# A change to a kernel

A Trainium2 kernel in raw Bass. Each change is traced through the code before it is run; then its result is given, and at the end why.

## The inputs

From the reference program:

~~~python
kernel_name = 'mk_prb_d2_jaxref_r8_5f08c1'
~~~

The reference program's inputs, by name, type and shape:

~~~text
L0_attn_x: float32 [1, 2048, 256]
L0_attn_Wqk: float32 [256, 256]
L0_attn_bqk: float32 [256]
L0_attn_Wv: float32 [256, 256]
L0_attn_bv: float32 [256]
L0_attn_Wu: float32 [256, 256]
L0_attn_bu: float32 [256]
L0_attn_Wo: float32 [256, 256]
L0_attn_bo: float32 [256]
L0_attn_ln_g: float32 [256]
L0_attn_ln_b: float32 [256]
L0_ffn_router_weight: float32 [8, 256]
L0_ffn_sh_gate: float32 [1024, 256]
L0_ffn_sh_up: float32 [1024, 256]
L0_ffn_sh_down: float32 [256, 1024]
L0_ffn_r_gate: float32 [128, 256]
L0_ffn_r_up: float32 [128, 256]
L0_ffn_r_down: float32 [256, 128]
L1_attn_W_q: float32 [256, 256]
L1_attn_W_dkv: float32 [64, 256]
L1_attn_W_uk: float32 [256, 64]
L1_attn_W_uv: float32 [256, 64]
L1_attn_W_o_w: float32 [256, 256]
L1_attn_W_o_b: float32 [256]
L1_ffn_gate_w: float32 [704, 256]
L1_ffn_up_w: float32 [704, 256]
L1_ffn_down_w: float32 [256, 704]
L1_ffn_gate_s: float32 [704]
L1_ffn_up_s: float32 [704]
L1_ffn_down_s: float32 [256]
~~~

## The kernel

This version passes the check below. Parts that the changes do not touch are left out, as marked.

~~~python
from contextlib import ExitStack
import concourse.bass as bass
from concourse import mybir
F32 = mybir.dt.float32
F32R = mybir.dt.float32r
BF16 = mybir.dt.bfloat16
ALU = mybir.AluOpType
ACT = mybir.ActivationFunctionType
AX_X = mybir.AxisListType.X
P = 128
T = 2048
D = 256
HEADS = 16
DH = D // HEADS
BLK = 512
NB = T // BLK
TPB = BLK // P
KD = D // P
INTER = 1024
MS = INTER // P
M0 = MS + 1
NR = 8
LAT = 64
M1 = 6
EPS = 1e-5
PAIRS = HEADS // 2
STACK = 3 * DH
QK_SCALE = 1.0 / DH ** 0.5
HI, LO = 0, 1
PASSES = ((HI, HI), (HI, LO), (LO, HI))
NEG = -1e30
LEAD, LAG = 12, 2
NSTK = 3
RAW1 = KD * 512 + KD * 264 + KD * D + 2 * KD * M0 * P + M0 * D
RAW2 = KD * D + KD * 2 * LAT + 2 * D + 2 * KD * M1 * P + M1 * D + KD * D
def tally(plan, signals):
    count, table = {}, {}
    for step in plan:
        for name, n in signals[step[0]]:
            count[name] = count.get(name, 0) + n
            table[name, step] = count[name]
    return table
def stage1_plan():
    plan = [("ln", 0), ("w", 0), ("w", 1), ("T", 0, 0), ("T", 0, 1), ("wp", 2), ("proj", 0), ("w", 3), ("proj", 1),
            ("proj", 2), ("w", 4), ("proj", 3), ("w", 5), ("xb", 0)]
    for b in range(NB):
# ... lines 47 to 54 left out
        plan += [("ffn", b, MS), ("comb", b), ("kv", b)]
        if b + 1 < NB:
            plan.append(("T", b + 1, 1))
        plan += [("down", TPB * b + i) for i in range(TPB)]
    return plan
SIGNALS1 = {
    "w": [("w_hi", 1), ("w_lo", 1)],
    "wp": [("w_hi", 1), ("wp_lo", 1)],
    "ln": [("stats", TPB), ("aggr", TPB), ("vareps", 1), ("rstd", 1), ("ln_done", TPB)],
    "xb": [("xb_done", 1)],
    "T": [("T_done", 1), ("T_hi", 1), ("T_lo", 1)],
    "proj": [("proj_done", 1), ("z_done", 2), ("top_done", 1), ("zrelu", 1), ("act_z", 2), ("q_done", 1), ("zt", 1), ("quv", 2)],
    "ffn": [("gu_done", 1), ("tanh_done", 1), ("w_done", 1), ("h_raw", 1), ("h_hi", 1), ("h_lo", 1)],
    "kv": [("kv_done", 1)],
    "comb": [("gap", 1), ("egap", 1), ("comb_step", 3)],
    "down": [("down_done", 1), ("routed", 1), ("res_done", 1)],
}
def stage2_plan():
    def a(b):
        return [[("qT", b, 0)], [("qT", b, 1)], [("out", b, 0)], [("out", b, 1)], [("oT", b, 0)], [("oT", b, 1)],
                [("wo", b, 0)], [("wo", b, 1), ("ln2", b), ("xb2", b)], [], [("xT", b, 0), ("xT", b, 1)]]
    plan = [("w2", 0), ("kvx",)] + [s for piece in a(0)[:2] for s in piece]
    rest = [("w2d",), ("w2", 1), ("w2", 2), ("w2", 3), ("w2", 4), ("w2p", 5), ("w2", 6), ("w2p", 7)]
    for piece in a(0)[2:]:
        plan += piece + rest[:1]
        rest = rest[1:]
    plan += rest
    for b in range(NB):
        own = [[("q", b, 0), ("q", b, 1), ("st", b, 0)], [("c", b)], [("f1", b, 0)], [("k", b, 0), ("k", b, 1), ("st", b, 1)],
               [("v", b, 0), ("v", b, 1)], [("f1", b, 1)], [("f1", b, 2)], [("f1", b, 3)], [("f1", b, 4)], [("f1", b, 5)],
               [("d1", b, 0), ("d1", b, 1)]]
        other = a(b + 1) if b + 1 < NB else []
        for k, piece in enumerate(own):
            plan += piece
            if k < len(other):
                plan += other[k]
    return plan
SIGNALS2 = {
    "w2": [("w2_hi", 1), ("w2_lo", 1)],
    "w2p": [("w2_hi", 1), ("w2p_lo", 1)],
    "w2d": [("scaled", 3)],
    "kvx": [("kv_raw", 1), ("kv_hi", 1), ("kv_lo", 1)],
    "qT": [("T2_done", 1), ("T2_hi", 1), ("T2_lo", 1)],
    "oT": [("T2_done", 1), ("T2_hi", 1), ("T2_lo", 1)],
    "xT": [("T2_done", 1), ("T2_hi", 1), ("T2_lo", 1)],
    "out": [("nat_done", 1), ("o_stats", 2), ("o_aggr", 2), ("o_eps", 1), ("o_rstd", 1), ("o_norm", 1),
            ("o_gate", 3), ("nat_free", 1)],
    "wo": [("nat_done", 1), ("nat_free", 1)],
    "ln2": [("stats2", TPB), ("aggr2", TPB), ("vareps2", 1), ("rstd2", 1), ("ln2_done", TPB)],
    "xb2": [("xb2_done", 1)],
    "q": [("col_done", 1), ("col_hi", 1), ("col_lo", 1)],
    "k": [("col_done", 1), ("col_hi", 1), ("col_lo", 1)],
    "c": [("col_done", 1), ("col_hi", 1), ("col_lo", 1)],
    "v": [("nat_done", 1), ("nat_free", 1)],
    "f1": [("gu2_done", 1), ("tanh2_done", 1), ("w2_done", 1), ("h2_raw", 1), ("h2_hi", 1), ("h2_lo", 1)],
    "st": [("staged", 16 * 6)],
    "d1": [("nat_done", 1), ("nat_free", 1)],
}
def stage3_plan():
    steps = [(j, p) for j in range(NB) for p in range(PAIRS)]
    maxima, ends, begins, turn = [], [], [], []
    for s in steps:
        begins.append(len(maxima) + 1)
        maxima.append(("ld", *s))
        for n, unit in enumerate((i, c, e) for i in range(TPB) for c in range(s[0] + 1) for e in range(2)):
# ... lines 120 to 126 left out
    plan, done, products, extras = [], 0, [], []
    for n, s in enumerate(steps):
        count = TPB * (s[0] + 1)
# ... lines 130 to 167 left out
def build(nc, A, out):
    plan1, plan2, plan3 = stage1_plan(), stage2_plan(), stage3_plan()
    at1, at2, at3 = tally(plan1, SIGNALS1), tally(plan2, SIGNALS2), tally(plan3, SIGNALS3)
    def before(plan, step, kinds, n=1):
        where = plan.index(step)
        for s in reversed(plan[:where]):
            if s[0] in kinds:
                n -= 1
                if n == 0:
                    return s
        return None
    ctx = ExitStack()
    with ctx:
        def sb(name, shape, dt=F32, scope=ctx):
            return scope.enter_context(nc.sbuf_tensor(name, shape, dt))
        x = sb("x_res", [P, T // P, D])
        ident = sb("ident", [P, P])
        mvar = sb("mvar", [P, 3, TPB, 2])
        stat = sb("stat", [P, 3, TPB, 6])
        rstd = sb("rstd_c", [P, 3, TPB])
        veps = sb("veps_c", [P, 3, TPB])
# ... lines 189 to 191 left out
        un = sb("un", [P, T // P, D], F32, s12)
        wo0 = sb("wo0", [P, 2, KD, D], F32R, s12)
        lng = sb("lng", [P, D], F32, s12)
        lnb = sb("lnb", [P, D], F32, s12)
# ... lines 196 to 240 left out
        on = sb("on", [P, TPB, D], F32, s2)
# ... lines 242 to 257 left out
        cxT = sb("cxT", [P, 2, 2 * P], F32, s23)
        rden = sb("rden", [P, 2, 2, 4], F32, s23)
        cx = sb("cx", [P, 2, TPB, D], F32, s23)
        fT = sb("fT", [P, 2, KD, P], F32R, s23)
        yo = sb("yo", [P, 2, D], F32, s23)
        s23.close()
        s12.close()
        bank = [ctx.enter_context(nc.psum_tensor(f"bank{i}", [P, 512], F32)) for i in range(4)]
        pairA = ctx.enter_context(nc.psum_tensor("pairA", [P, 2, 512], F32))
        pairB = ctx.enter_context(nc.psum_tensor("pairB", [P, 2, 512], F32))
        gu = [pairA, pairB]
        scr_q = nc.dram_tensor("scr_q", [HEADS, STACK + 1, T], F32, kind="Internal").ap()
        scr_k = nc.dram_tensor("scr_k", [HEADS, STACK + 1, T], F32, kind="Internal").ap()
        names = {n for sig in (SIGNALS1, SIGNALS2, SIGNALS3) for v in sig.values() for n, _ in v}
        names |= {"x_first", "x_rest", "z_bias_in", "qv_in", "gate_up_in", "down_in", "const_in", "mhalf_set",
                  "raw2_in", "vec2_in", "ones_set", "ones_stored", "vv_set", "cmask_in", "ln_halved", "ident_in", "slot_zero"}
        names |= {f"stack_in{i}" for i in range(NSTK)} | {f"{n}{i}" for n in ("m_row", "fin_stored") for i in range(2)}
        S = {n: ctx.enter_context(nc.semaphore(n)) for n in sorted(names)}
        def wait1(eng, name, step):
            eng.wait_ge(S[name], at1[name, step])
        def wait2(eng, name, step):
            eng.wait_ge(S[name], at2[name, step])
        def wait3(eng, name, step):
            eng.wait_ge(S[name], at3[name, step])
        def wait_stacks(eng, j, p):
            s = j * PAIRS + p
            eng.wait_ge(S[f"stack_in{s % NSTK}"], 64 * (s // NSTK + 1))
        def wait_row(eng, s):
            eng.wait_ge(S[f"m_row{s % 2}"], 32 * (s // 2 + 1))
        def last(plan, kinds):
            return before(plan + [("end",)], ("end",), kinds)
        def stage1_over(eng):
            for name, kinds in (("down_done", "down"), ("kv_done", "kv"), ("res_done", "down"), ("h_hi", "ffn"),
                                ("h_lo", "ffn"), ("act_z", "proj"), ("quv", "proj"), ("q_done", "proj"), ("egap", "comb")):
                wait1(eng, name, last(plan1, (kinds,)))
        def stage2_over(eng):
            for name, kinds in (("nat_done", "d1"), ("nat_free", "d1"), ("col_lo", "k"), ("T2_hi", "xT"), ("T2_lo", "xT"),
                                ("h2_hi", "f1"), ("h2_lo", "f1"), ("o_gate", "out"), ("staged", "st")):
                wait2(eng, name, last(plan2, (kinds,)))
        def product(pe, out, lhsT, rhs, n, start=True, stop=True):
            steps = [(k, a, b) for k in range(n) for a, b in PASSES]
            for i, (k, a, b) in enumerate(steps):
                mm = pe.matmul(out, lhsT(a, k), rhs(b, k), start=start and i == 0, stop=stop and i == len(steps) - 1)
            return mm
        def tiles(i, w=P):
            return slice(i * w, (i + 1) * w)
        def landing(raw, shapes):
            at, views = 0, []
            for k, n in shapes:
                views.append(raw[:, at:at + k * n].rearrange("p (k n) -> p k n", k=k))
                at += k * n
            return views
# ... lines 310 to 315 left out
        raw2v = landing(raw2, [(KD, D), (KD, 2 * LAT), (1, D), (1, D), (KD, M1 * P), (KD, M1 * P), (M1, D), (KD, D)])
        source2 = ["w_q1", "w_c1", "w_k1", "w_v1", "w_gate1", "w_up1", "w_down1", "w_o1"]
        def halves2(i):
            if i in (2, 3):
                return raw2v[i][0:LAT, 0, :], split2[i][:, HI, :], split2[i][:, LO, :]
            return raw2v[i], split2[i][:, HI], split2[i][:, LO]
# ... lines 322 to 324 left out
        def _(sp):
            x_v = A["x"].rearrange("(n p) d -> p n d", p=P)
            sp.dma_start(x[:, 0:TPB, :], x_v[:, 0:TPB, :]).then_inc(S["x_first"], 16)
            for i in range(6):
                sp.dma_start(raw1v[i], A[source1[i]].rearrange("(k p) n -> p k n", p=P)).then_inc(S[arrived1[i][0]], 16)
                if i == 0:
                    sp.dma_start(ident[:], A["ident"]).then_inc(S["ident_in"], 16)
                if i == 1:
                    sp.dma_start(bias_z[:], A["bias_z"].partition_broadcast(P)).then_inc(S["z_bias_in"], 16)
            sp.dma_start(x[:, TPB:, :], x_v[:, TPB:, :]).then_inc(S["x_rest"], 16)
            sp.dma_start(bo0[:], A["b_o"].partition_broadcast(P)).then_inc(S["x_rest"], 16)
            sp.dma_start(lng[:], A["ln_g"].partition_broadcast(P)).then_inc(S["const_in"], 16)
            sp.dma_start(lnb[:], A["ln_b"].partition_broadcast(P)).then_inc(S["const_in"], 16)
            sp.dma_start(bdmask[:], A["head_mask"]).then_inc(S["const_in"], 16)
            stage1_over(sp)
            for i in range(8):
                if i in (2, 3):
                    sp.dma_start(raw2v[i][0:LAT, 0, :], A[source2[i]]).then_inc(S["raw2_in"], 16)
                else:
                    sp.dma_start(raw2v[i], A[source2[i]].rearrange("(k p) n -> p k n", p=P)).then_inc(S["raw2_in"], 16)
            sp.dma_start(gs1[:], A["gate_s1"]).then_inc(S["vec2_in"], 16)
            sp.dma_start(us1[:], A["up_s1"]).then_inc(S["vec2_in"], 16)
            sp.dma_start(ds1[:], A["down_s1"].partition_broadcast(P)).then_inc(S["vec2_in"], 16)
            sp.dma_start(bo1[:], A["b_o1"].partition_broadcast(P)).then_inc(S["vec2_in"], 16)
            sp.wait_ge(S["ones_set"], 2)
            for c in range(T // P):
                sp.dma_start(scr_k[:, STACK, tiles(c)], ones_row[:, 1, :]).then_inc(S["ones_stored"], 16)
                sp.dma_start(scr_q[:, STACK, tiles(c)], ones_row[:, 0, :]).then_inc(S["ones_stored"], 16)
            for step in plan2:
                if step[0] == "st":
# ... lines 355 to 361 left out
            stage2_over(sp)
            sp.wait_ge(S["ones_stored"], 2 * 16 * (T // P))
            sp.dma_start(cmask[:], A["causal"]).then_inc(S["cmask_in"], 16)
            out_v = out.rearrange("(n p) d -> p n d", p=P)
            for step in plan3:
                if step[0] == "ld":
                    _, j, p = step
                    s = j * PAIRS + p
                    if s < NSTK:
                        sp.wait_ge(S["slot_zero"], 2 * (s + 1))
                    else:
                        jj, pp = divmod(s - NSTK, PAIRS)
# ... lines 374 to 393 left out
        def _(pe):
            def turn(psum, src, i):
                return pe.transpose(psum, src, ident[:])
            pe.wait_ge(S["ident_in"], 16)
            for step in plan1:
                kind = step[0]
# ... lines 400 to 408 left out
                elif kind == "proj":
# ... lines 410 to 419 left out
                    product(pe, bank_n[0][:], lhs, lambda a, k: wqv[:, a, k, :], KD)
                    product(pe, bank_n[1][:, 0:264], lhs, lambda a, k: wur[:, a, k, :], KD).then_inc(S["proj_done"], 1)
                elif kind == "ffn":
                    _, b, m = step
# ... lines 424 to 430 left out
                    product(pe, gu[f % 2][:, 0, :], lambda a, k: wg[:, a, k, tiles(m)], rhs, KD)
                    product(pe, gu[f % 2][:, 1, :], lambda a, k: wup[:, a, k, tiles(m)], rhs, KD).then_inc(S["gu_done"], 1)
                elif kind == "kv":
                    b = step[1]
# ... lines 435 to 456 left out
            for step in plan2:
                kind = step[0]
                if kind in ("qT", "oT", "xT"):
# ... lines 460 to 463 left out
                    if kind == "oT":
                        wait2(pe, "o_gate", ("out", b, 1))
                    if kind == "xT":
                        wait2(pe, "ln2_done", ("ln2", b))
                    for i in range(TPB):
                        src = qn[:, TPB * b + i, tiles(k)] if kind == "qT" else on[:, i, tiles(k)]
                        mm = turn(bank_T[:, tiles(i)], src, i)
                    mm.then_inc(S["T2_done"], 1)
                elif kind in ("out", "wo", "v", "d1"):
# ... lines 473 to 475 left out
                    if u >= 2:
                        pe.wait_ge(S["nat_free"], u - 1)
                    if kind == "out":
                        wait2(pe, "kv_lo", ("kvx",))
                        wait2(pe, "T2_lo", ("qT", b, 1))
                    if kind == "wo":
                        wait2(pe, "T2_lo", ("oT", b, 1))
                        wait1(pe, "w_lo", ("w", 5))
                    if kind == "v":
                        wait2(pe, "col_lo", ("c", b))
                        wait2(pe, "w2_lo", ("w2", 3))
                    if kind == "d1":
                        wait2(pe, "h2_lo", ("f1", b, M1 - 1))
                        wait2(pe, "w2_lo", ("w2", 6))
                    for t in range(2):
                        i = 2 * pair + t
# ... lines 492 to 501 left out
                        else:
                            mm = product(pe, o[:, tiles(t, D)], lambda a, m: hT2[:, a, m, tiles(i)],
                                         lambda a, m: wd1[:, a, m, :], M1)
                    mm.then_inc(S["nat_done"], 1)
                elif kind in ("q", "c", "k"):
                    b = step[1]
# ... lines 508 to 510 left out
                    else:
                        wait2(pe, "kv_raw", ("kvx",))
                    rhs = lambda a, k: xT2[:, a, k, :]
                    if kind == "q":
                        wait2(pe, "T2_lo", ("xT", b, 1))
                        wait2(pe, "w2_lo", ("w2", 0))
                        mm = product(pe, bank[0][:], lambda a, k: wq1[:, a, k, tiles(step[2])], rhs, KD)
                    elif kind == "c":
                        wait2(pe, "w2_lo", ("w2", 1))
                        mm = product(pe, bank[0][:], lambda a, k: wc1[:, a, k, :], rhs, KD)
                    else:
                        wait2(pe, "col_lo", ("c", b))
                        wait2(pe, "w2_lo", ("w2", 2))
                        mm = product(pe, bank[0][:], lambda a, k: wk1[:, a, tiles(step[2])],
                                     lambda a, k: cT[0:LAT, a, :], 1)
                    mm.then_inc(S["col_done"], 1)
                elif kind == "f1":
                    _, b, m = step
                    f = b * M1 + m
                    if f == 0:
                        wait2(pe, "w2_lo", ("w2", 4))
                        wait2(pe, "w2p_lo", ("w2p", 5))
                    if f >= 2:
                        wait2(pe, "h2_raw", ("f1", *divmod(f - 2, M1)))
                    rhs = lambda a, k: xT2[:, a, k, :]
                    product(pe, gu[f % 2][:, 0, :], lambda a, k: wg1[:, a, k, tiles(m)], rhs, KD)
                    product(pe, gu[f % 2][:, 1, :], lambda a, k: wu1[:, a, k, tiles(m)], rhs, KD)\
                        .then_inc(S["gu2_done"], 1)
            stage2_over(pe)
            wait2(pe, "w2p_lo", ("w2p", 7))
            def misc_free(step):
                prev = before(plan3, step, ("mt", "ct", "fa", "fb"))
                if prev:
                    wait3(pe, {"mt": "m_neg", "ct": "cx_norm", "fa": "fin_lo", "fb": "fin_sum"}[prev[0]], prev)
            units = scores = 0
            for step in plan3:
# ... lines 547 to 575 left out
                elif kind == "pv":
# ... lines 577 to 579 left out
                    off = max(0, kt - TPB * j) * P
                    wait3(pe, "p_masked" if own[0] == "sxd" else "p_exp", own)
                    if kt == 0 and (j or p):
                        wait3(pe, "cx_out", before(plan3, step, ("cx",)))
# ... lines 584 to 612 left out
        def _(act):
# ... lines 614 to 643 left out
                        wait1(act, "wp_lo", ("wp", 2))
                    if b:
                        wait1(act, "down_done", ("down", TPB * b - 1))
                    act.activation(hT1[:, HI, m, :], hr1[:, f % 2, :], ACT.Copy).then_inc(S["h_hi"], 1)
                elif kind == "comb":
                    b = step[1]
                    wait1(act, "gap", step)
                    act.activation(gate[:, 1, tiles(b, TPB)], gate[:, 0, tiles(b, TPB)], ACT.Exp).then_inc(S["egap"], 1)
            stage1_over(act)
            act.wait_ge(S["raw2_in"], 16 * 8)
            for step in plan2:
                kind = step[0]
                if kind in ("w2", "w2p"):
                    raw, hi, lo = halves2(step[1])
                    if step[1] == 6:
                        wait2(act, "scaled", ("w2d",))
                    act.activation(hi, raw, ACT.Copy).then_inc(S["w2_hi"], 1)
                elif kind == "kvx":
                    wait2(act, "kv_raw", step)
                    act.activation(kvb[:, HI], kvr[:], ACT.Copy).then_inc(S["kv_hi"], 1)
                elif kind in ("qT", "oT", "xT"):
                    _, b, k = step
                    wait2(act, "T2_done", step)
                    to = xT2 if kind == "xT" else qT2
                    act.activation(to[:, HI, k, :], bank_T[:], ACT.Copy).then_inc(S["T2_hi"], 1)
                elif kind in ("q", "k"):
                    _, b, hf = step
                    wait2(act, "col_done", step)
                    prev = before(plan2, step, ("st",))
                    if prev:
                        wait2(act, "staged", prev)
                    elif hf == 0:
                        wait2(act, "w2_lo", ("w2", 6))
                        wait2(act, "w2p_lo", ("w2p", 7))
                    act.activation(qks[:, HI, hf, :], bank[0][:], ACT.Copy).then_inc(S["col_hi"], 1)
                elif kind == "c":
                    wait2(act, "col_done", step)
                    act.activation(cT[0:LAT, HI, :], bank[0][0:LAT, :], ACT.Copy).then_inc(S["col_hi"], 1)
                elif kind == "f1":
                    _, b, m = step
                    f = b * M1 + m
                    wait2(act, "gu2_done", step)
                    if f == 0:
                        wait2(act, "scaled", ("w2d",))
                    if f >= 2:
                        wait2(act, "h2_raw", ("f1", *divmod(f - 2, M1)))
                    act.activation(tg2[:, f % 2, :], gu[f % 2][:, 0, :], ACT.Tanh, scale=gs1[:, m:m + 1])\
                        .then_inc(S["tanh2_done"], 1)
                    wait2(act, "h2_raw", step)
                    if b:
                        wait2(act, "nat_done", ("d1", b - 1, 1))
                    act.activation(hT2[:, HI, m, :], hr2[:, f % 2, :], ACT.Copy).then_inc(S["h2_hi"], 1)
            stage2_over(act)
            for step in plan3:
                kind = step[0]
                if kind == "mt":
                    _, j, p = step
                    s = j * PAIRS + p
                    wait3(act, "m_turned", step)
                    if s >= 2:
                        wait_row(act, s - 2)
                    act.activation(mT[:, s % 2, :], bank[1][0:2 * TPB, 0:P], ACT.Copy, scale=-1.0)\
                        .then_inc(S["m_neg"], 1)
                elif kind in ("sx", "sxd"):
                    _, j, p, kt = step
# ... lines 709 to 731 left out
        def _(dve):
            def normalise(which, source, to, count, sems, waits):
                stats, aggr, eps, rs, done = sems
                for i in range(count):
                    dve.bn_stats(stat[:, which, i, :], source(i)).then_inc(S[stats], 1)
                dve.wait_ge(S[stats], waits[stats])
                for i in range(count):
                    dve.bn_aggr(mvar[:, which, i, :], stat[:, which, i, :]).then_inc(S[aggr], 1)
                dve.wait_ge(S[aggr], waits[aggr])
                dve.tensor_scalar(veps[:, which, 0:count], mvar[:, which, 0:count, 1], EPS, None, ALU.add)\
                    .then_inc(S[eps], 1)
                dve.wait_ge(S[rs], waits[rs])
                for i in range(count):
                    dve.tensor_scalar(to(i), source(i), mvar[:, which, i, 0:1], rstd[:, which, i:i + 1],
                                      ALU.subtract, ALU.mult).then_inc(S[done[i]], 1)
            def low(out, raw, hi, sem, scale=1.0):
                if scale == 1.0:
                    dve.tensor_tensor(out, raw, hi, ALU.subtract).then_inc(S[sem], 1)
                else:
                    dve.scalar_tensor_tensor(out, raw, scale, hi, ALU.mult, ALU.subtract).then_inc(S[sem], 1)
            for step in plan1:
                kind = step[0]
                if kind == "ln":
                    b = step[1]
                    if b == 0:
                        dve.wait_ge(S["x_first"], 16)
                    else:
                        dve.wait_ge(S["x_rest"], 32)
                        wait1(dve, "T_done", ("T", b - 1, 1))
                        wait1(dve, "ln_done", ("ln", b - 1))
                    normalise(0, lambda i: x[:, TPB * b + i, :], lambda i: xn1[:, i, :], TPB,
                              ("stats", "aggr", "vareps", "rstd", ["ln_done"] * TPB),
                              {n: at1[n, step] for n in ("stats", "aggr", "rstd")})
                elif kind == "w":
                    i = step[1]
# ... lines 767 to 772 left out
                elif kind == "proj":
# ... lines 774 to 777 left out
                    if n >= 2:
                        wait1(dve, "quv", ("proj", n - 2))
                        wait1(dve, "q_done", ("proj", n - 2))
                    dve.tensor_tensor(z[:, n % 2, 0:512], bank_n[0][:], bias_z[:, 0:512], ALU.add).then_inc(S["z_done"], 1)
                    dve.tensor_tensor(z[:, n % 2, 512:776], bank_n[1][:, 0:264], bias_z[:, 512:776], ALU.add)\
                        .then_inc(S["z_done"], 1)
# ... lines 784 to 791 left out
                elif kind == "ffn":
# ... lines 793 to 795 left out
                    dve.scalar_tensor_tensor(tg1[:, f % 2, :], tg1[:, f % 2, :], 1.0, gu[f % 2][:, 0, :],
                                             ALU.add, ALU.mult).then_inc(S["w_done"], 1)
                    if f >= 2:
                        wait1(dve, "h_lo", ("ffn", *divmod(f - 2, M0)))
# ... lines 800 to 802 left out
                elif kind == "comb":
                    b = step[1]
                    sl = tiles(b, TPB)
                    wait1(dve, "top_done", ("proj", TPB * b + TPB - 1))
                    dve.tensor_tensor(gate[:, 0, sl], top[:, sl, 1], top[:, sl, 0], ALU.subtract).then_inc(S["gap"], 1)
                    wait1(dve, "egap", step)
                    c0 = at1["comb_step", step] - 3
                    dve.tensor_scalar(gate[:, 2, sl], gate[:, 1, sl], 1.0, None, ALU.add).then_inc(S["comb_step"], 1)
                    dve.wait_ge(S["comb_step"], c0 + 1)
                    dve.reciprocal(gate[:, 2, sl], gate[:, 2, sl]).then_inc(S["comb_step"], 1)
                    dve.wait_ge(S["comb_step"], c0 + 2)
                    dve.scalar_tensor_tensor(gate[:, 3, sl], gate[:, 1, sl], 1.0, gate[:, 2, sl], ALU.add, ALU.mult)\
                        .then_inc(S["comb_step"], 1)
                elif kind == "down":
# ... lines 817 to 820 left out
                    wait1(dve, "xb_done", ("xb", b))
                    o = bank_n[n % 2]
                    dve.scalar_tensor_tensor(x[:, n, :], o[:, D:], gate[:, 3, n:n + 1], x[:, n, :], ALU.mult, ALU.add)\
                        .then_inc(S["routed"], 1)
                    wait1(dve, "routed", step)
                    dve.tensor_tensor(x[:, n, :], o[:, 0:D], x[:, n, :], ALU.add).then_inc(S["res_done"], 1)
            stage1_over(dve)
            dve.wait_ge(S["raw2_in"], 16 * 8)
            dve.wait_ge(S["const_in"], 16 * 3)
            for step in plan2:
                kind = step[0]
                if kind == "w2":
                    raw, hi, lo = halves2(step[1])
                    wait2(dve, "w2_hi", step)
                    low(lo, raw, hi, "w2_lo")
                elif kind == "w2d":
                    dve.wait_ge(S["vec2_in"], 16 * 4)
                    s0 = at2["scaled", step] - 3
                    dve.tensor_tensor(gus1[:], gs1[:], us1[:], ALU.mult).then_inc(S["scaled"], 1)
                    dve.wait_ge(S["scaled"], s0 + 1)
                    dve.tensor_scalar(gs1[:], gs1[:], 0.5, None, ALU.mult).then_inc(S["scaled"], 1)
                    for_all = ds1[:].unsqueeze(1).broadcast_to([P, M1, D])
                    dve.scalar_tensor_tensor(raw2v[6], raw2v[6], 0.5, for_all, ALU.mult, ALU.mult).then_inc(S["scaled"], 1)
                elif kind == "kvx":
                    for_both = bdmask[:].unsqueeze(1).broadcast_to([P, 2, P])
                    kv = bank_kv[:, 0:D].rearrange("p (h e) -> p h e", h=2)
                    dve.tensor_tensor(kvr[:], kv, for_both, ALU.mult).then_inc(S["kv_raw"], 1)
                    wait2(dve, "kv_hi", step)
                    wait2(dve, "kv_raw", step)
                    low(kvb[:, LO], kvr[:], kvb[:, HI], "kv_lo")
                    dve.tensor_scalar(lng[:], lng[:], 0.5, None, ALU.mult).then_inc(S["ln_halved"], 1)
                    dve.tensor_scalar(lnb[:], lnb[:], 0.5, None, ALU.mult).then_inc(S["ln_halved"], 1)
                elif kind in ("qT", "oT", "xT"):
                    _, b, k = step
                    to = xT2 if kind == "xT" else qT2
                    wait2(dve, "T2_hi", step)
                    low(to[:, LO, k, :], bank_T[:], to[:, HI, k, :], "T2_lo")
                elif kind == "out":
                    _, b, pair = step
                    o = bank_n[(at2["nat_done", step] - 1) % 2]
                    wait2(dve, "nat_done", step)
                    prev = before(plan2, step, ("out",))
                    if prev:
                        wait2(dve, "nat_free", prev)
                    if b:
                        wait2(dve, "T2_done", ("xT", b - 1, 1))
                    normalise(1, lambda t: o[:, tiles(t, D)], lambda t: on[:, 2 * pair + t, :], 2,
                              ("o_stats", "o_aggr", "o_eps", "o_rstd", ["o_norm", "nat_free"]),
                              {n: at2[n, step] for n in ("o_stats", "o_aggr", "o_rstd")})
                elif kind == "wo" or kind == "d1":
                    _, b, pair = step
                    o = bank_n[(at2["nat_done", step] - 1) % 2]
                    n = TPB * b + 2 * pair
                    wait2(dve, "nat_done", step)
                    if kind == "d1":
                        wait2(dve, "xb2_done", ("xb2", b))
                    dve.tensor_tensor(x[:, n:n + 2, :], o[:].rearrange("p (t d) -> p t d", t=2), x[:, n:n + 2, :], ALU.add)\
                        .then_inc(S["nat_free"], 1)
                elif kind == "ln2":
                    b = step[1]
                    wait2(dve, "nat_free", ("wo", b, 1))
                    wait2(dve, "T2_done", ("oT", b, 1))
                    if b:
                        wait2(dve, "ln2_done", ("ln2", b - 1))
                    normalise(2, lambda i: x[:, TPB * b + i, :], lambda i: on[:, i, :], TPB,
                              ("stats2", "aggr2", "vareps2", "rstd2", ["ln2_done"] * TPB),
                              {n: at2[n, step] for n in ("stats2", "aggr2", "rstd2")})
# ... lines 888 to 894 left out
                elif kind == "v":
                    _, b, pair = step
                    o = bank_n[(at2["nat_done", step] - 1) % 2]
                    n = TPB * b + 2 * pair
                    wait2(dve, "nat_done", step)
                    dve.wait_ge(S["vv_set"], 2)
                    dve.tensor_copy(vv[:, n:n + 2, :, 0:DH], o[:].rearrange("p (t h d) -> p t h d", t=2, h=HEADS))\
                        .then_inc(S["nat_free"], 1)
                elif kind == "f1":
                    _, b, m = step
                    f = b * M1 + m
                    wait2(dve, "tanh2_done", step)
                    dve.scalar_tensor_tensor(tg2[:, f % 2, :], tg2[:, f % 2, :], 1.0, gu[f % 2][:, 0, :],
                                             ALU.add, ALU.mult).then_inc(S["w2_done"], 1)
                    if f >= 2:
                        wait2(dve, "h2_lo", ("f1", *divmod(f - 2, M1)))
                    wait2(dve, "w2_done", step)
                    dve.scalar_tensor_tensor(hr2[:, f % 2, :], gu[f % 2][:, 1, :], gus1[:, m:m + 1], tg2[:, f % 2, :],
                                             ALU.mult, ALU.mult).then_inc(S["h2_raw"], 1)
            stage2_over(dve)
            dve.wait_ge(S["cmask_in"], 16)
            units = 0
            for step in plan3:
                kind = step[0]
                if kind == "mx":
# ... lines 920 to 923 left out
                    if c < j:
                        dve.tensor_reduce(to, scores[:], AX_X, ALU.max).then_inc(S["mx_red"], 1)
                    else:
                        w = (i + 1) * P
                        if units >= 2:
                            dve.wait_ge(S["mx_red"], units - 1)
                        dve.tensor_tensor_reduce(junk[:, units % 2, 0:w], scores[:, 0:w], cmask[:, BLK - w:], 1.0, 0.0,
                                                 ALU.add, ALU.max, to).then_inc(S["mx_red"], 1)
                    units += 1
                elif kind == "mr":
# ... lines 934 to 939 left out
                elif kind == "ct":
# ... lines 941 to 951 left out
                    for t in range(2):
                        to = cx[:, j % 2].rearrange("p (h t) (g d) -> p t g h d", t=2, d=DH)[:, t, 2 * p:2 * p + 2]
                        scale = rden[:, p % 2, t, :].rearrange("p (e h) -> p e h", e=2).unsqueeze(3)\
                            .broadcast_to([P, 2, 2, DH])
                        dve.tensor_tensor(to, turned[:, t, :, :, 0:DH], scale, ALU.mult).then_inc(S["cx_norm"], 1)
                elif kind == "fa":
                    wait3(dve, "fin_hi", step)
                    low(fT[:, LO], bank[1][:, 0:D].rearrange("p (k t) -> p k t", k=KD), fT[:, HI], "fin_lo")
                elif kind == "fb":
# ... lines 961 to 963 left out
                    if n >= 2:
                        dve.wait_ge(S[f"fin_stored{i % 2}"], 16 * (n // 2))
                    dve.tensor_tensor(yo[:, i % 2, :], bank[1][:, 0:D], x[:, n, :], ALU.add).then_inc(S["fin_sum"], 1)
        @block.gpsimd
        def _(pool):
            pool.memset(mhalf[:], -0.5).then_inc(S["mhalf_set"], 1)
            pool.wait_ge(S["mhalf_set"], 1)
            def power(which, count, sem_in, value, sem_out):
                pool.wait_ge(S[sem_in], value)
                pool.tensor_tensor(rstd[:, which, 0:count], veps[:, which, 0:count], mhalf[:, 0:count], ALU.pow)\
                    .then_inc(S[sem_out], 1)
# ... lines 975 to 1011 left out
            stage1_over(pool)
            pool.memset(ones_row[:, 0], 0.0).then_inc(S["ones_set"], 1)
            pool.memset(ones_row[:, 1], 1.0).then_inc(S["ones_set"], 1)
            pool.memset(vv[:, :, :, DH + 1:], 0.0).then_inc(S["vv_set"], 1)
            pool.memset(vv[:, :, :, DH], 1.0).then_inc(S["vv_set"], 1)
            for step in plan2:
                kind = step[0]
                if kind == "w2p":
                    raw, hi, lo = halves2(step[1])
                    wait2(pool, "w2_hi", step)
                    pool.tensor_tensor(lo, raw, hi, ALU.subtract).then_inc(S["w2p_lo"], 1)
                elif kind == "out":
                    _, b, pair = step
                    prev = before(plan2, step, ("out",))
                    if prev:
                        wait2(pool, "nat_free", prev)
                    power(1, 2, "o_eps", at2["o_eps", step], "o_rstd")
                    wait2(pool, "o_norm", step)
                    wait2(pool, "nat_free", step)
                    pool.wait_ge(S["ln_halved"], 2)
                    g0 = at2["o_gate", step] - 3
                    sl = slice(2 * pair, 2 * pair + 2)
                    pool.tensor_tensor(on[:, sl, :], on[:, sl, :], lng[:].unsqueeze(1).broadcast_to([P, 2, D]), ALU.mult)\
                        .then_inc(S["o_gate"], 1)
                    pool.wait_ge(S["o_gate"], g0 + 1)
                    pool.tensor_tensor(on[:, sl, :], on[:, sl, :], lnb[:].unsqueeze(1).broadcast_to([P, 2, D]), ALU.add)\
                        .then_inc(S["o_gate"], 1)
                    pool.wait_ge(S["o_gate"], g0 + 2)
                    n = TPB * b + 2 * pair
                    pool.tensor_tensor(on[:, sl, :], on[:, sl, :], un[:, n:n + 2, :], ALU.mult)\
                        .then_inc(S["o_gate"], 1)
                elif kind == "ln2":
                    b = step[1]
                    if b:
                        wait2(pool, "ln2_done", ("ln2", b - 1))
                    power(2, TPB, "vareps2", at2["vareps2", step], "rstd2")
                elif kind == "xb2":
                    b = step[1]
                    pool.wait_ge(S["vec2_in"], 16 * 4)
                    wait2(pool, "ln2_done", ("ln2", b))
                    sl = tiles(b, TPB)
                    pool.tensor_tensor(x[:, sl, :], x[:, sl, :], bo1[:].unsqueeze(1).broadcast_to([P, TPB, D]), ALU.add)\
                        .then_inc(S["xb2_done"], 1)
                elif kind == "f1":
                    _, b, m = step
                    f = b * M1 + m
                    wait2(pool, "h2_hi", step)
                    pool.tensor_tensor(hT2[:, LO, m, :], hr2[:, f % 2, :], hT2[:, HI, m, :], ALU.subtract)\
                        .then_inc(S["h2_lo"], 1)
            stage2_over(pool)
            for slot in range(NSTK):
                pool.memset(ks[:, slot, :].bitcast(F32), 0.0).then_inc(S["slot_zero"], 1)
                pool.memset(qs[:, slot].bitcast(F32), 0.0).then_inc(S["slot_zero"], 1)
            for step in plan3:
                if step[0] == "sxd":
# ... lines 1067 to 1073 left out
def kernel(**inputs):
# ... lines 1075 to 1078 left out
    def padded(w, axis):
        pad = [(0, 0)] * w.ndim
        pad[axis] = (0, M1 * P - w.shape[axis])
        return np.pad(w, pad)
# ... lines 1083 to 1115 left out
    for name, value in laid.items():
        value = np.ascontiguousarray(value)
        arrays[f"in_{name}"] = value
        aps[name] = nc.dram_tensor(f"in_{name}", value.shape, mybir.dt.from_np(value.dtype), kind="ExternalInput").ap()
    out = nc.dram_tensor("out_y", (T, D), F32, kind="ExternalOutput").ap()
# ... lines 1121 to 1124 left out
~~~

## The check

Each version is built for the chip and then run in the instruction-level simulator with its race detector on. The run must end, and the outputs must be finite and agree with the reference within bounds. A version can fail by a data race, a semaphore race, a deadlock, NaN or inf, wrong values, a read of memory that it has not written, or a refusal by the build. The simulator fills memory that was never written with NaN and refuses most reads of bytes that still belong to an earlier tile.

## Change 1, to the kernel above

~~~diff
--- before.py
+++ after.py
@@ -70,35 +70,35 @@
     "down": [("down_done", 1), ("routed", 1), ("res_done", 1)],
 }
 def stage2_plan():
-    def a(b):
-        return [[("qT", b, 0)], [("qT", b, 1)], [("out", b, 0)], [("out", b, 1)], [("oT", b, 0)], [("oT", b, 1)],
-                [("wo", b, 0)], [("wo", b, 1), ("ln2", b), ("xb2", b)], [], [("xT", b, 0), ("xT", b, 1)]]
-    plan = [("w2", 0), ("kvx",)] + [s for piece in a(0)[:2] for s in piece]
-    rest = [("w2d",), ("w2", 1), ("w2", 2), ("w2", 3), ("w2", 4), ("w2p", 5), ("w2", 6), ("w2p", 7)]
-    for piece in a(0)[2:]:
-        plan += piece + rest[:1]
-        rest = rest[1:]
-    plan += rest
+    def chain(b):
+        return {"qT": [("qT", b, 0)], "qT'": [("qT", b, 1)], "out": [("out", b, 0)], "out'": [("out", b, 1)],
+                "oT": [("oT", b, 0)], "oT'": [("oT", b, 1)], "wo": [("wo", b, 0)],
+                "wo'": [("wo", b, 1), ("ln2", b), ("xb2", b)], "xT": [("xT", b, 0)], "xT'": [("xT", b, 1)]}
+    first = chain(0)
+    plan = [("kvx",)] + first["qT"] + [("w2", 0)] + first["qT'"] + first["out"] + first["out'"]
+    plan += [("w2", 1), ("w2", 2), ("w2", 3)] + first["oT"] + first["oT'"] + first["wo"] + first["wo'"]
+    plan += [("w2s",), ("w2p", 5), ("w2", 4)] + first["xT"] + first["xT'"]
     for b in range(NB):
-        own = [[("q", b, 0), ("q", b, 1), ("st", b, 0)], [("c", b)], [("f1", b, 0)], [("k", b, 0), ("k", b, 1), ("st", b, 1)],
-               [("v", b, 0), ("v", b, 1)], [("f1", b, 1)], [("f1", b, 2)], [("f1", b, 3)], [("f1", b, 4)], [("f1", b, 5)],
-               [("d1", b, 0), ("d1", b, 1)]]
-        other = a(b + 1) if b + 1 < NB else []
-        for k, piece in enumerate(own):
-            plan += piece
-            if k < len(other):
-                plan += other[k]
+        nxt = chain(b + 1) if b + 1 < NB else dict.fromkeys(first, [])
+        plan += [("q", b, 0)] + nxt["qT"] + [("q", b, 1), ("st", b, 0), ("c", b)] + nxt["qT'"]
+        if b == 0:
+            plan += [("w2d",), ("w2", 6), ("w2p", 7)]
+        plan += [("f1", b, 0)] + nxt["out"] + [("k", b, 0)]
+        plan += nxt["out'"] + [("k", b, 1), ("st", b, 1), ("f1", b, 1), ("v", b, 0)]
+        plan += [("v", b, 1), ("f1", b, 2)] + nxt["oT"] + [("f1", b, 3)] + nxt["oT'"] + nxt["wo"] + nxt["wo'"]
+        plan += [("f1", b, 4), ("f1", b, 5), ("d1", b, 0)] + nxt["xT"] + [("d1", b, 1)] + nxt["xT'"]
     return plan
 SIGNALS2 = {
     "w2": [("w2_hi", 1), ("w2_lo", 1)],
     "w2p": [("w2_hi", 1), ("w2p_lo", 1)],
-    "w2d": [("scaled", 3)],
-    "kvx": [("kv_raw", 1), ("kv_hi", 1), ("kv_lo", 1)],
+    "w2s": [("scaled", 2)],
+    "w2d": [("down_scaled", 1)],
+    "kvx": [("kv_raw", 1), ("kv_hi", 1), ("kv_lo", 1), ("ln_halved", 2)],
     "qT": [("T2_done", 1), ("T2_hi", 1), ("T2_lo", 1)],
     "oT": [("T2_done", 1), ("T2_hi", 1), ("T2_lo", 1)],
     "xT": [("T2_done", 1), ("T2_hi", 1), ("T2_lo", 1)],
-    "out": [("nat_done", 1), ("o_stats", 2), ("o_aggr", 2), ("o_eps", 1), ("o_rstd", 1), ("o_norm", 1),
-            ("o_gate", 3), ("nat_free", 1)],
+    "out": [("nat_done", 1), ("o_stats", 2), ("o_aggr", 2), ("o_eps", 1), ("o_rstd", 1), ("o_centred", 1),
+            ("o_norm", 2), ("o_gate", 1), ("nat_free", 1)],
     "wo": [("nat_done", 1), ("nat_free", 1)],
     "ln2": [("stats2", TPB), ("aggr2", TPB), ("vareps2", 1), ("rstd2", 1), ("ln2_done", TPB)],
     "xb2": [("xb2_done", 1)],
@@ -270,7 +270,7 @@
         scr_k = nc.dram_tensor("scr_k", [HEADS, STACK + 1, T], F32, kind="Internal").ap()
         names = {n for sig in (SIGNALS1, SIGNALS2, SIGNALS3) for v in sig.values() for n, _ in v}
         names |= {"x_first", "x_rest", "z_bias_in", "qv_in", "gate_up_in", "down_in", "const_in", "mhalf_set",
-                  "raw2_in", "vec2_in", "ones_set", "ones_stored", "vv_set", "cmask_in", "ln_halved", "ident_in", "slot_zero"}
+                  "raw2_in", "vec2_in", "ones_set", "ones_stored", "vv_set", "cmask_in", "ident_in", "slot_zero"}
         names |= {f"stack_in{i}" for i in range(NSTK)} | {f"{n}{i}" for n in ("m_row", "fin_stored") for i in range(2)}
         S = {n: ctx.enter_context(nc.semaphore(n)) for n in sorted(names)}
         def wait1(eng, name, step):
@@ -656,7 +656,7 @@
                 if kind in ("w2", "w2p"):
                     raw, hi, lo = halves2(step[1])
                     if step[1] == 6:
-                        wait2(act, "scaled", ("w2d",))
+                        wait2(act, "down_scaled", ("w2d",))
                     act.activation(hi, raw, ACT.Copy).then_inc(S["w2_hi"], 1)
                 elif kind == "kvx":
                     wait2(act, "kv_raw", step)
@@ -673,8 +673,7 @@
                     if prev:
                         wait2(act, "staged", prev)
                     elif hf == 0:
-                        wait2(act, "w2_lo", ("w2", 6))
-                        wait2(act, "w2p_lo", ("w2p", 7))
+                        wait2(act, "w2_lo", ("w2", 4))
                     act.activation(qks[:, HI, hf, :], bank[0][:], ACT.Copy).then_inc(S["col_hi"], 1)
                 elif kind == "c":
                     wait2(act, "col_done", step)
@@ -684,12 +683,15 @@
                     f = b * M1 + m
                     wait2(act, "gu2_done", step)
                     if f == 0:
-                        wait2(act, "scaled", ("w2d",))
+                        wait2(act, "scaled", ("w2s",))
                     if f >= 2:
                         wait2(act, "h2_raw", ("f1", *divmod(f - 2, M1)))
                     act.activation(tg2[:, f % 2, :], gu[f % 2][:, 0, :], ACT.Tanh, scale=gs1[:, m:m + 1])\
                         .then_inc(S["tanh2_done"], 1)
                     wait2(act, "h2_raw", step)
+                    if f == 0:
+                        wait2(act, "w2_lo", ("w2", 6))
+                        wait2(act, "w2p_lo", ("w2p", 7))
                     if b:
                         wait2(act, "nat_done", ("d1", b - 1, 1))
                     act.activation(hT2[:, HI, m, :], hr2[:, f % 2, :], ACT.Copy).then_inc(S["h2_hi"], 1)
@@ -744,6 +746,24 @@
                 for i in range(count):
                     dve.tensor_scalar(to(i), source(i), mvar[:, which, i, 0:1], rstd[:, which, i:i + 1],
                                       ALU.subtract, ALU.mult).then_inc(S[done[i]], 1)
+            def normalise_gain(source, to, gain, bias, count, sems, waits):
+                stats, aggr, eps, rs, centred, done = sems
+                for i in range(count):
+                    dve.bn_stats(stat[:, 1, i, :], source(i)).then_inc(S[stats], 1)
+                dve.wait_ge(S[stats], waits[stats])
+                for i in range(count):
+                    dve.bn_aggr(mvar[:, 1, i, :], stat[:, 1, i, :]).then_inc(S[aggr], 1)
+                dve.wait_ge(S[aggr], waits[aggr])
+                dve.tensor_scalar(veps[:, 1, 0:count], mvar[:, 1, 0:count, 1], EPS, None, ALU.add).then_inc(S[eps], 1)
+                for i in range(count):
+                    dve.scalar_tensor_tensor(to(i), source(i), mvar[:, 1, i, 0:1], gain, ALU.subtract, ALU.mult)\
+                        .then_inc(S[centred[i]], 1)
+                dve.wait_ge(S[rs], waits[rs])
+                for name in set(centred):
+                    dve.wait_ge(S[name], waits[name])
+                for i in range(count):
+                    dve.scalar_tensor_tensor(to(i), to(i), rstd[:, 1, i:i + 1], bias, ALU.mult, ALU.add)\
+                        .then_inc(S[done], 1)
             def low(out, raw, hi, sem, scale=1.0):
                 if scale == 1.0:
                     dve.tensor_tensor(out, raw, hi, ALU.subtract).then_inc(S[sem], 1)
@@ -833,14 +853,16 @@
                     raw, hi, lo = halves2(step[1])
                     wait2(dve, "w2_hi", step)
                     low(lo, raw, hi, "w2_lo")
-                elif kind == "w2d":
+                elif kind == "w2s":
                     dve.wait_ge(S["vec2_in"], 16 * 4)
-                    s0 = at2["scaled", step] - 3
+                    s0 = at2["scaled", step] - 2
                     dve.tensor_tensor(gus1[:], gs1[:], us1[:], ALU.mult).then_inc(S["scaled"], 1)
                     dve.wait_ge(S["scaled"], s0 + 1)
                     dve.tensor_scalar(gs1[:], gs1[:], 0.5, None, ALU.mult).then_inc(S["scaled"], 1)
+                elif kind == "w2d":
                     for_all = ds1[:].unsqueeze(1).broadcast_to([P, M1, D])
-                    dve.scalar_tensor_tensor(raw2v[6], raw2v[6], 0.5, for_all, ALU.mult, ALU.mult).then_inc(S["scaled"], 1)
+                    dve.scalar_tensor_tensor(raw2v[6], raw2v[6], 0.5, for_all, ALU.mult, ALU.mult)\
+                        .then_inc(S["down_scaled"], 1)
                 elif kind == "kvx":
                     for_both = bdmask[:].unsqueeze(1).broadcast_to([P, 2, P])
                     kv = bank_kv[:, 0:D].rearrange("p (h e) -> p h e", h=2)
@@ -864,9 +886,10 @@
                         wait2(dve, "nat_free", prev)
                     if b:
                         wait2(dve, "T2_done", ("xT", b - 1, 1))
-                    normalise(1, lambda t: o[:, tiles(t, D)], lambda t: on[:, 2 * pair + t, :], 2,
-                              ("o_stats", "o_aggr", "o_eps", "o_rstd", ["o_norm", "nat_free"]),
-                              {n: at2[n, step] for n in ("o_stats", "o_aggr", "o_rstd")})
+                    wait2(dve, "ln_halved", ("kvx",))
+                    normalise_gain(lambda t: o[:, tiles(t, D)], lambda t: on[:, 2 * pair + t, :], lng[:], lnb[:], 2,
+                                   ("o_stats", "o_aggr", "o_eps", "o_rstd", ["o_centred", "nat_free"], "o_norm"),
+                                   {n: at2[n, step] for n in ("o_stats", "o_aggr", "o_rstd", "o_centred", "nat_free")})
                 elif kind == "wo" or kind == "d1":
                     _, b, pair = step
                     o = bank_n[(at2["nat_done", step] - 1) % 2]
@@ -1027,19 +1050,9 @@
                         wait2(pool, "nat_free", prev)
                     power(1, 2, "o_eps", at2["o_eps", step], "o_rstd")
                     wait2(pool, "o_norm", step)
-                    wait2(pool, "nat_free", step)
-                    pool.wait_ge(S["ln_halved"], 2)
-                    g0 = at2["o_gate", step] - 3
                     sl = slice(2 * pair, 2 * pair + 2)
-                    pool.tensor_tensor(on[:, sl, :], on[:, sl, :], lng[:].unsqueeze(1).broadcast_to([P, 2, D]), ALU.mult)\
-                        .then_inc(S["o_gate"], 1)
-                    pool.wait_ge(S["o_gate"], g0 + 1)
-                    pool.tensor_tensor(on[:, sl, :], on[:, sl, :], lnb[:].unsqueeze(1).broadcast_to([P, 2, D]), ALU.add)\
-                        .then_inc(S["o_gate"], 1)
-                    pool.wait_ge(S["o_gate"], g0 + 2)
                     n = TPB * b + 2 * pair
-                    pool.tensor_tensor(on[:, sl, :], on[:, sl, :], un[:, n:n + 2, :], ALU.mult)\
-                        .then_inc(S["o_gate"], 1)
+                    pool.tensor_tensor(on[:, sl, :], on[:, sl, :], un[:, n:n + 2, :], ALU.mult).then_inc(S["o_gate"], 1)
                 elif kind == "ln2":
                     b = step[1]
                     if b:
~~~

### Trace

1. The hunks in diff order.
 - `stage2_plan`: the order of all stage 2 steps; `w2d` splits into `w2s` and `w2d`.
 - `SIGNALS2`: `scaled` 2, `down_scaled` 1, `ln_halved` 2 under `kvx`, `o_centred` 1, `o_norm` 2, `o_gate` 1.
 - `names`: `ln_halved` leaves the literal set.
 - Activation: `("w2", 6)` waits on `down_scaled`; the first `q` waits on `w2_lo` of `("w2", 4)` only; the first tanh waits on `w2s`; the first `hT2` write waits on `("w2", 6)` and `("w2p", 7)`.
 - Vector: new `normalise_gain`, touching stat/mvar/veps/rstd slot 1, `on`, `lng`, `lnb` and the two natural banks; `w2s` and `w2d` branches; the `out` branch.
 - GpSimd: `out` loses the gain multiply and the bias add, the waits on `nat_free` of the step and on `ln_halved`, and the two waits on `o_gate` between them.

2. Is every step still in the plan exactly once? The head gives kvx, qT, w2 0, qT', out, out', w2 1..3, oT, oT', wo, wo' with ln2 and xb2, w2s, w2p 5, w2 4, xT, xT'. Loop 0 adds w2d, w2 6, w2p 7. Each loop holds q 0/1, st 0/1, c, k 0/1, v 0/1, f1 0..5, d1 0/1 and all ten pieces of `nxt`. In loop 3 `dict.fromkeys(first, [])` gives empty lists under the same keys. `plan +=` mutates only `plan`. Complete.

3. Can the new order deadlock? It cannot if every wait points to an earlier step or to an earlier part of its own step. First trip: the first `q` on Activation needs `("w2", 4)`, which is in the head. PE `c` needs w2 1, `k` needs w2 2 and `v` needs w2 3, all in the head. `f1` 0 on PE needs w2 4 and w2p 5, both in the head. Activation at `f1` 0 waits for w2 6 and w2p 7 before `h2_hi`; both stand before `f1` 0 in the plan, and neither low half needs `h2_hi`. Pool reaches w2p 7 after out(0), ln2, xb2 and w2p 5, none of which needs `f1`. Middle trip, b=1: out(2) on Vector waits on `T2_done` of xT(1,1), which closes loop 0. `f1(2,0)` waits on `nat_done` of d1(1,1), placed in loop 1. d1 waits on xb2(b), placed one loop earlier. Last trip: no `nxt`, all backward. No cycle appears in the printed waits.

4. Do counts stay right? `w2_hi` is raised only by Activation, in order w2 0,1,2,3, w2p 5, w2 4, w2 6, w2p 7, so `wait2` values are 1..8 in plan order. `w2_lo` comes only from Vector: w2 4 gives 5 and w2 6 gives 6. `w2p_lo` comes from Pool: 1 and 2. `nat_done` and `nat_free` both rise once per out, wo, v and d1 step, PE and Vector walking one plan; `pe.wait_ge(S["nat_free"], u - 1)` remains valid. `normalise_gain` raises o_stats 2, o_aggr 2, o_eps 1, o_centred 1, nat_free 1 and o_norm 2, matching the table. `ln_halved` receives two increments in `kvx` and its value is 2; its name now comes from the table. No count is off.

5. Is the natural bank released too early? `nat_free` now fires on the second centring instruction. Its reads are bn_stats and the centring itself; the second pass reads `to(i)`, not `o`. The first centring precedes the second on Vector, which the Trainium skill calls a strict FIFO. The PSUM bank is no longer needed, so the release holds.

6. Same-engine read after write in the second pass: the Trainium skill warns that the drain does not make this safe without a semaphore. `for name in set(centred)` waits on `o_centred` and `nat_free` at this step's values, covering i=0 and i=1. `mvar` is covered by the `o_aggr` wait and `rstd` by the `o_rstd` wait. `lng` and `lnb` were halved by Vector, and `wait2(dve, "ln_halved", ("kvx",))` covers them. All reads are closed.

7. Can slot 1 statistics be overwritten while the second pass of the preceding out still reads? stat: the last reader is `bn_aggr`, which Vector waited for through `o_aggr`. mvar: the last reader is centring, and Vector waits on `nat_free` of the previous out. veps: Pool's power read it before raising `o_rstd`, which Vector waited for. rstd: Pool writes it in the next out, and `nat_free` of the previous out no longer proves the second pass finished. However Pool itself executed `wait2(pool, "o_norm", step)` in that previous out, with both increments counted. That line orders the rstd rewrite.

8. `on` is now written before the `o_rstd` wait. Who last touched it? For pair 0 and pair 1 of one block the slices differ. For block b+1, ln2(b) wrote all four slices and PE transposed them for xT(b); `wait2(dve, "T2_done", ("xT", b - 1, 1))` precedes the call, and PE had waited on `ln2_done`. Pool's gate multiply of block b finished before oT(b), since PE waited on `o_gate` of `("out", b, 1)`: value 2(b+1), both pairs. ln2(b) waits on `T2_done` of oT(b,1). Ordered.

9. Pool's gate multiply reads `on` after `o_norm` of both tiles, so losing `nat_free` costs nothing: `o_norm` comes after the explicit wait on it. The removed chain waits belonged to removed instructions. The result is (x−mean)·g·rstd + b, algebraically what the old passes made.

10. Are the operands legal? Centring has one PSUM tensor `o`, SBUF gain [P,D] and an SBUF scalar; the skill allows one PSUM tensor input. The second pass has two SBUF tensors starting at partition 0. Legal.

11. Rotating buffers under the new order. xT2: xT(b+1,0) follows f1(b,5), q and c on PE, whose matmuls complete in order by the skill, so `T2_done` implies those reads ended. qT2: qT(b+1,0) sits after q(b,0), and its previous reader wo(b) is a loop earlier; oT(b+1) follows both out steps. cT: c(b+1) follows v(b) and k(b) on PE. qks: q(b,1) precedes st(b,0), k(b,0) waits on that st, and q(b+1,0) waits on st(b,1). hT2: f1(b+1,0) waits on d1(b,1). Ordered. The waits guarding bank_T and bank[0] are partly left out, but they sit outside the diff.

12. Split scaling. `w2s` waits for all four vectors; gus1 reads gs1, then `s0 + 1` with s0 = 0 precedes the in-place halving. Tanh waits on scaled 2. `w2d` reads ds1, whose arrival Vector waited for in `w2s`. Activation reads raw2v[6] after `down_scaled`, and the low half follows `w2_hi`. Closed.

13. Relaxed guard at the first `q`: formerly it required all raw weights split before `qks` was written, which suggests shared bytes with raw2. raw2 columns are 0–2815 for pieces 0–4, 2816–4351 for piece 5, 4352–5887 for piece 6 and 5888–6399 for piece 7. `w2_lo` of w2 4 covers pieces 0–4, and 2048 columns of qks would fit there. Piece 5 is not covered at `q`; by `f1` PE has waited for it, so hT2 is covered for 5, 6 and 7. Where qks, cT, tg2 and hr2 lie is in left-out declarations, so this cannot be closed in full; no printed line shows an overlap with pieces 5 to 7.

14. End of stage: the last steps are out(3,1), xT(3,1), k(3,1), st(3,1), f1(3,5) and d1(3,1); `stage2_over` takes their tallies, and `o_gate` becomes 8. These remain final totals.

15. No fault emerges on the printed lines. The riskiest new access is Pool's rewrite of `rstd` slot 1 against the late second pass, closed by `wait2(pool, "o_norm", step)`. What remains is the unseen placement behind the relaxed `qks` guard, a possible data race only. The forecast is a pass.

Verdict before the run: it passes the check (chance of passing: 79 in 100).

### Result

The version passed the check.

## Why change 1 passed

A near version deadlocked:

~~~text
DeadlockException: Deadlock detected!
simulate(): machine quiescent with 6 timeline(s) still parked — deadlock:
  Core 0: ACT waits for DVE, DVE waits for PL, PL waits for ACT.
  Core 0: ACT is stuck at I-8501 (EventSemaphore, just before kernel.py:697): w2_lo (Sem197) is 5 and must be >= 6. DVE I-10633 (TensorTensor, kernel.py:769) would add 1, but comes 5 instructions after I-10626, where DVE is stuck.
  Core 0: DVE is stuck at I-10626 (EventSemaphore, just before kernel.py:765): o_rstd (Sem163) is 2 and must be >= 3. PL I-13164 (TensorTensor, kernel.py:996) would add 1, but comes 2 instructions after I-13161, where PL is stuck; 5 more instructions would add to it.
[cut]
~~~

From that version to this one:

~~~diff
--- before.py
+++ after.py
@@ -82,7 +82,7 @@
         nxt = chain(b + 1) if b + 1 < NB else dict.fromkeys(first, [])
         plan += [("q", b, 0)] + nxt["qT"] + [("q", b, 1), ("st", b, 0), ("c", b)] + nxt["qT'"]
-        plan += [("f1", b, 0)] + nxt["out"] + [("k", b, 0)]
         if b == 0:
             plan += [("w2d",), ("w2", 6), ("w2p", 7)]
+        plan += [("f1", b, 0)] + nxt["out"] + [("k", b, 0)]
         plan += nxt["out'"] + [("k", b, 1), ("st", b, 1), ("f1", b, 1), ("v", b, 0)]
         plan += [("v", b, 1), ("f1", b, 2)] + nxt["oT"] + [("f1", b, 3)] + nxt["oT'"] + nxt["wo"] + nxt["wo'"]
~~~

The fragile place is the first trip of stage 2. Activation's new guard at `f == 0` waits on `w2_lo` of `("w2", 6)` and `w2p_lo` of `("w2p", 7)` before it raises `h2_hi`. Each engine walks one plan in order, so both steps must precede `("f1", 0, 0)`. The line `plan += [("w2d",), ("w2", 6), ("w2p", 7)]`, placed before `plan += [("f1", b, 0)] + nxt["out"] + [("k", b, 0)]`, ensures it.

The near version swaps these lines. Its message shows Activation with `w2_lo` at 5, needing 6. Vector is stuck in the out step of block 1, with `o_rstd` at 2 (the two outs of block 0) and needing 3. Pool is stuck earlier, very likely at `wait2(pool, "h2_hi", step)`, which Activation would satisfy only after its guard. Even without the out step the swap would hang: Vector's `("w2", 6)` waits on `w2_hi`, which Activation issues after the blocked `f1`.

The deciding rule comes from the code and the message: a wait must point to work that its producer reaches without needing what the waiter does behind that wait. The other new risk, an early centring pass with a later second pass, is held by the waits over `set(centred)` and by Pool's `wait2(pool, "o_norm", step)` before the next `rstd` write.

On a chip. No chip run of this version is shown, and a pass in the simulator leaves that open.

The trace in hindsight. The forecast was right. Step 3 decided it: it placed w2 6 and w2p 7 before `f1` 0 and checked that Pool reaches w2p 7 without needing `f1`. That is the property the near version breaks. The recount agrees: `w2_lo` 5 and 6, `w2_hi` up to 8, `o_gate` 8, and raw2 pieces ending at column 6399. Step 13 rested on left-out declarations for where `qks` lies, and guessed that it fits under pieces 0 to 4. The pass settles that doubt for the checker: the relaxed guard gave no reported race. Step 11 also left the guards of `bank_T` and `bank[0]` unseen.

To carry over. When a change moves a guard to a later step and reorders a plan that every engine walks in order, check that each step the guard names stands before the guarded step. Then follow each producer's own earlier waits back to see that none needs what the guarded engine does behind the guard.
